# A change to a kernel

A Trainium2 kernel in raw Bass for eight cores. Each change is traced through the code before it is run; then its result is given, and at the end why.

## The inputs

From the reference program:

~~~python
kernel_name = 'mk_prb_d1_jaxref_1024_f3efc2'
def setup_inputs(seed: int = 0):
    np.random.seed(seed)
    _w = jnp.asarray
    def _L0_attn_setup():
        import jax, jax.numpy as jnp
        import numpy as np
        NUM_HEADS = 16
        DIM = 1024
        HARMONICS = 32
        B, L = (2, 2048)
        def holo_linear(x, basis, phase, amp):
            resonance = jnp.einsum('bli,hi->blh', x, basis)
            w = amp * jnp.cos(phase)
            return jnp.einsum('blh,oh->blo', resonance, w)
        key = jax.random.key(seed)
        ks = jax.random.split(key, 13)
        two_pi = 2.0 * np.pi
        def make_proj(k0, k1):
            basis = jax.random.normal(k0, (HARMONICS, DIM), dtype=jnp.float32)
            basis = basis / jnp.linalg.norm(basis, axis=1, keepdims=True)
            phase = jax.random.normal(k1, (DIM, HARMONICS), dtype=jnp.float32) * two_pi
            amp = jnp.ones((DIM, HARMONICS), dtype=jnp.float32) / HARMONICS
            return (basis, phase, amp)
        x = jax.random.normal(ks[0], (B, L, DIM), dtype=jnp.float32)
        bq, pq, aq = make_proj(ks[1], ks[2])
        bk, pk, ak = make_proj(ks[3], ks[4])
        bv, pv, av = make_proj(ks[5], ks[6])
        bo, po, ao = make_proj(ks[7], ks[8])
        return {'x': x, 'basis_q': bq, 'phase_q': pq, 'amp_q': aq, 'basis_k': bk, 'phase_k': pk, 'amp_k': ak, 'basis_v': bv, 'phase_v': pv, 'amp_v': av, 'basis_o': bo, 'phase_o': po, 'amp_o': ao}
    _L0_attn_in = _L0_attn_setup()
    def _L0_ffn_setup():
        import jax, jax.numpy as jnp
        import numpy as np
        B, S, D = (1, 2048, 1024)
        E, K, F = (8, 2, 1408)
        NS = 2
        SCALE = 2.5
        def _swiglu_mlp(x, wg, wu, wd):
            return jax.nn.silu(x @ wg) * (x @ wu) @ wd
        key = jax.random.key(seed)
        ks = jax.random.split(key, 8)
        s = 0.02
        return {'hidden_states': jax.random.normal(ks[0], (B, S, D), jnp.float32), 'gate_w': jax.random.normal(ks[1], (E, D), jnp.float32) * s, 'w_gate': jax.random.normal(ks[2], (E, D, F), jnp.float32) * s, 'w_up': jax.random.normal(ks[3], (E, D, F), jnp.float32) * s, 'w_down': jax.random.normal(ks[4], (E, F, D), jnp.float32) * s, 'sw_gate': jax.random.normal(ks[5], (D, F * NS), jnp.float32) * s, 'sw_up': jax.random.normal(ks[6], (D, F * NS), jnp.float32) * s, 'sw_down': jax.random.normal(ks[7], (F * NS, D), jnp.float32) * s}
    _L0_ffn_in = _L0_ffn_setup()
    _d = {
        "L0_attn_x": _L0_attn_in["x"],
        "L0_attn_basis_q": _L0_attn_in["basis_q"],
        "L0_attn_phase_q": _L0_attn_in["phase_q"],
        "L0_attn_amp_q": _L0_attn_in["amp_q"],
        "L0_attn_basis_k": _L0_attn_in["basis_k"],
        "L0_attn_phase_k": _L0_attn_in["phase_k"],
        "L0_attn_amp_k": _L0_attn_in["amp_k"],
        "L0_attn_basis_v": _L0_attn_in["basis_v"],
        "L0_attn_phase_v": _L0_attn_in["phase_v"],
        "L0_attn_amp_v": _L0_attn_in["amp_v"],
        "L0_attn_basis_o": _L0_attn_in["basis_o"],
        "L0_attn_phase_o": _L0_attn_in["phase_o"],
        "L0_attn_amp_o": _L0_attn_in["amp_o"],
        "L0_ffn_gate_w": _L0_ffn_in["gate_w"],
        "L0_ffn_w_gate": _L0_ffn_in["w_gate"],
        "L0_ffn_w_up": _L0_ffn_in["w_up"],
        "L0_ffn_w_down": _L0_ffn_in["w_down"],
        "L0_ffn_sw_gate": _L0_ffn_in["sw_gate"],
        "L0_ffn_sw_up": _L0_ffn_in["sw_up"],
        "L0_ffn_sw_down": _L0_ffn_in["sw_down"],
    }
    _x0 = _d["L0_attn_x"]
    _d["L0_attn_x"] = jax.random.normal(jax.random.fold_in(jax.random.key(seed), 1), (8, 2048, 1024), dtype=_x0.dtype)
    del _x0
    return _d
~~~

## The kernel

This version passes the check below. Parts that the changes do not touch are left out, as marked.

~~~python
import numpy as np
from contextlib import ExitStack
import concourse.bass as bass
import concourse.mybir as mybir
from concourse.bass_utils import run_bass_kernel_spmd
F32 = mybir.dt.float32
BF16 = mybir.dt.bfloat16
I32 = mybir.dt.int32
AF = mybir.ActivationFunctionType
ALU = mybir.AluOpType
AX = mybir.AxisListType.X
T = 2048
D = 1024
NC8 = 8
NT = 16
NTG = 4
NHEAD = 16
HARM = 32
E = 8
NFM = 11
# ... lines 21 to 26 left out
TWO_PI = 6.283185307179586
HALF_PI = 1.5707963267948966
INV_2PI = 1.0 / TWO_PI
PI_LO = 3.1415925
# ... lines 31 to 37 left out
CASTS = [(1, 4), (1, 5)] + [(e, j) for e in range(DIRECT, E) for j in range(WPIECES)]
SECOND = ((0, 1), (2, 3))
NG = NHEAD // 4
KEYS = [(qb, g, kc) for qb in range(NTG) for g in range(NG) for kc in range(NT)]
NKEY = len(KEYS)
NSTEP = 2 * NKEY
NUNIT = NFS * NTG
# ... lines 45 to 53 left out
def step_of(q):
    return min(s for s in range(NSTEP) if blocks_done(s) > q)
def units_at(s, part):
# ... lines 57 to 67 stand in the diff
    "dxa", "dxb", "t_dn", "v_o", "doa", "dob",
    "t_g", "t_u", "t_gt", "t_x0", "t_x1", "t_y", "a_si", "a_x0", "a_x1", "a_y",
    "v_g", "v_gt", "v_y", "d_g00", "d_g01", "d_g1", "d_g2", "g_scd",
# ... lines 71 to 73 left out
def build_nc():
    nc = bass.Bass("TRN2", target_bir_lowering=False)
    x_h = nc.dram_tensor("x", [T, D], F32, kind="ExternalInput")
    par_h = nc.dram_tensor("par", [128, NPAR], F32, kind="ExternalInput")
    w_gate_h = nc.dram_tensor("w_gate", [E, D, 1408], F32, kind="ExternalInput")
    w_up_h = nc.dram_tensor("w_up", [E, D, 1408], F32, kind="ExternalInput")
    w_down_h = nc.dram_tensor("w_down", [E, 1408, D], F32, kind="ExternalInput")
    sw_gate_h = nc.dram_tensor("sw_gate", [D, 2816], F32, kind="ExternalInput")
    sw_up_h = nc.dram_tensor("sw_up", [D, 2816], F32, kind="ExternalInput")
    sw_down_h = nc.dram_tensor("sw_down", [2816, D], F32, kind="ExternalInput")
    out_h = nc.dram_tensor("out", [T, D], F32, kind="ExternalOutput")
    xn_d = nc.dram_tensor("xn_d", [T, D], BF16, kind="Internal")
    wg_d = nc.dram_tensor("wg_d", [E, D, 1408], BF16, kind="Internal")
    wu_d = nc.dram_tensor("wu_d", [E, D, 1408], BF16, kind="Internal")
    wdn_d = nc.dram_tensor("wdn_d", [E, 1408, D], BF16, kind="Internal")
    def sb(name, shape, dtype, stack, side=None):
        if side is None:
            return stack.enter_context(nc.sbuf_tensor(name, shape, dtype))
        return stack.enter_context(nc.sbuf_tensor(name, shape, dtype, side=side))
    def pt(name, shape, dtype, stack):
        return stack.enter_context(nc.psum_tensor(name, shape, dtype))
    so = ExitStack()
    ident_bf = sb("ident_bf", [128, 128], BF16, so)
    ident_f = sb("ident_f", [128, 128], F32, so)
    onesrow = sb("onesrow", [1, 128], BF16, so)
    epsln = sb("epsln", [128, 1], F32, so)
    bias128 = sb("bias128", [128, 1], F32, so)
    triu = sb("triu", [128, 128], BF16, so)
    ones_sq = sb("ones_sq", [128, 128], BF16, so)
    ls_f = sb("ls_f", [128, MT * NV], F32, so)
    tok_f = sb("tok_f", [128, MT], F32, so)
    list_w = sb("list_w", [128, E * MT], F32, so)
    tok_idx = sb("tok_idx", [128, 128], I32, so)
    ntile = sb("ntile", [128, 8], I32, so)
# ... lines 108 to 114 stand in the diff
    w_bf = sb("w_bf", [128, 4 * 256], BF16, st1)
    w_am = sb("w_am", [32, 512], BF16, st1)
    basq = sb("basq", [128, NC8 * HARM], BF16, st1)
    bask4 = sb("bask4", [128, NC8 * 128], BF16, st1)
    baso4 = sb("baso4", [128, NC8 * 128], BF16, st1)
    rhs48 = sb("rhs48", [128, NC8 * 48], BF16, st1)
    par = sb("par_sb", [128, NPAR], F32, st1)
    iota2d = sb("iota2d", [128, 128], F32, st1)
# ... lines 123 to 132 stand in the diff
    mv = [sb(f"mv{b}", [128, 2], F32, st1) for b in range(2)]
    std = [sb(f"std{b}", [128, 1], F32, st1) for b in range(2)]
    rstd = [sb(f"rstd{b}", [128, 1], F32, st1) for b in range(2)]
    nbias = [sb(f"nbias{b}", [128, 1], F32, st1) for b in range(2)]
    resq = [sb(f"resq{b}", [HARM, 512], BF16, st1) for b in range(2)]
    colmax = sb("colmax", [128, 20], F32, st1)
# ... lines 139 to 145 stand in the diff
    mk1 = sb("mk1", [128, 128], F32, st1)
    mk2 = sb("mk2", [128, 128], F32, st1)
    idxB_all = sb("idxB_all", [128, 128], F32, st1)
# ... lines 149 to 170 left out
    p_th = [pt(f"p_th{b}", [128, 1024], BF16, st1p) for b in range(2)]
    p_tl = [pt(f"p_tl{b}", [128, 1024], BF16, st1p) for b in range(2)]
    p_q = [pt(f"p_q{b}", [128, 512], F32, st1p) for b in range(2)]
# ... lines 174 to 177 left out
    g_all = sb("g_all", [128, NFS * T], BF16, st_g)
    wd_a = sb("wd_a", [128, WDA * D], BF16, st_g)
    st_x = ExitStack()
    xnh_fm = sb("xnh_fm", [128, NC8 * T], BF16, st_x)
    st_x.close()
    wd_b = sb("wd_b", [128, (NFS - WDA) * D], BF16, st_g)
    sb("wd_rest", [128, NC8 * T - (NFS - WDA) * D], BF16, st_g)
# ... lines 185 to 188 left out
    qp = sb("qp", [128, NG * T], BF16, st_a)
# ... lines 190 to 298 left out
    def weight_piece(e, j):
        b = e % 2
        kind, dst, src = weight_rows(e, j, (w_gate_h, w_up_h, w_down_h) if (e, j) not in CASTS
                                     else (wg_d, wu_d, wdn_d))
        c0, c1 = dst
# ... lines 304 to 307 left out
    def weight_rows(e, j, tensors):
        kind = j // 2
        c0, c1 = ((0, 4), (4, 8), (0, 4), (4, 8), (0, 6), (6, NFM))[j]
# ... lines 311 to 315 left out
    def tensor_program(te, S):
# ... lines 317 to 360 left out
        def expert(e):
# ... lines 362 to 436 left out
            def short_tile():
# ... lines 438 to 465 left out
                for q, rows in ((0, 128), (1, 128), (2, 96)):
                    mm = te.transpose(p_gt[:, q * 128:q * 128 + rows],
                                      g_tm[k % 2][0:rows, q * 128:(q + 1) * 128],
                                      ident_bf[0:rows, 0:rows])
# ... lines 470 to 475 left out
                for f in range(NFM):
                    off = (f % 3) * 128 + 32 * (f // 3)
                    for h in range(4):
                        mm = te.matmul(p_y[0][32 * h:32 * h + 32, 0:256],
                                       gT[k % 2][:, off:off + SHORT],
                                       wed[b][:, f * D + h * 256:f * D + h * 256 + 256],
# ... lines 482 to 497 left out
            return tile, short_tile, rest
        counts = count_registers(te)
# ... lines 500 to 506 stand in the diff
                r0 = 64 * half
                for h in range(half, NHEAD, 2):
                    c = h // 2
                    te.matmul(p_q[0][0:32, h * 32:(h + 1) * 32],
                              w_bf[r0:r0 + 64, c * 32:(c + 1) * 32],
                              w_bf[r0:r0 + 64, 256 + c * 32:256 + (c + 1) * 32],
                              start=True, stop=True)
                for h in range(half, NHEAD, 2):
                    c, q = h // 2, 32 * (h % 4)
                    mm = te.matmul(p_q[1][q:q + 32, (h // 4) * 128:(h // 4 + 1) * 128],
                                   w_bf[r0:r0 + 64, 512 + c * 32:512 + (c + 1) * 32],
# ... lines 518 to 523 stand in the diff
            if i >= 2:
                te.wait_ge(S["v_lg"], i - 1)
            elif i == 0:
                te.wait_ge(S["v_params"], 1)
            for c in range(NC8):
                te.matmul(p_g8[i % 2][:, 0:48], xnh_fm[:, c * T + i * 128:c * T + i * 128 + 128],
                          rhs48[:, c * 48:(c + 1) * 48], start=(c == 0), stop=False)
            for c in range(NC8):
                mm = te.matmul(p_g8[i % 2][:, 0:8], xnl_t[i % 2][:, c * 128:(c + 1) * 128],
# ... lines 533 to 587 stand in the diff
            mm = te.transpose(p_g8[0][0:1, k * 128:(k + 1) * 128], cm2[:, k:k + 1], ident_f[:])
        mm.then_inc(S["t_cm"], 1)
        te.wait_ge(S["v_mval"], 1)
# ... lines 591 to 597 stand in the diff
            if s >= 2:
                te.wait_ge(S["a_exp"], s - 1)
            for j in range(2):
                r0 = 32 * (2 * pr + j)
                mm = te.matmul(p_s[pr][:, j * 512:(j + 1) * 512],
                               resk4[r0:r0 + 32, kc * 128:(kc + 1) * 128],
                               qp[r0:r0 + 32, g * T + qb * 512:g * T + qb * 512 + 512],
                               start=True, stop=True)
            mm.then_inc(S["t_st"], 1)
        def weighted_values(k):
# ... lines 608 to 611 left out
            for bank, lhs in ((p_pv[0], resv[:, kc * HARM:(kc + 1) * HARM]),
# ... lines 613 to 618 left out
        def gate_up_block(q):
            m, part = q // 4, q % 4
            f, tg = m // NTG, m % NTG
            b, f0 = (f // 2) % 2, (f % 2) * 128
            if part == 1 and m in LS_UNITS:
# ... lines 624 to 631 left out
            if part == 0:
# ... lines 633 to 664 left out
        for tg in range(NTG):
            if tg == 0:
                te.wait_ge(S["v_pv"], 2 * NTG * NG)
            else:
                te.wait_ge(S["a_ro"], tg)
            te.wait_ge(S["v_rn"], NG * (tg + 1))
# ... lines 671 to 705 left out
    def vector_program(v, S):
        own = 0
        def chain(inst):
            nonlocal own
            own += 1
            inst.then_inc(S["v_self"], 1)
        v.wait_ge(S["g_iota"], 1)
# ... lines 713 to 717 left out
        v.memset(ones_sq[:], 1.0).then_inc(S["v_const"], 1)
        def expert(e):
            k0 = e * MT
            def tile(t):
                k = k0 + t
                def glu(blk):
# ... lines 724 to 729 left out
                    v.scalar_tensor_tensor(g_tm[k % 2][:, f0:f0 + fn], silu[n % 2][:, 0:fn],
                                           list_w[:, k:k + 1],
                                           p_u[n % 2][:, 0:fn],
                                           ALU.mult, ALU.mult).then_inc(S["v_g"], 1)
# ... lines 734 to 751 left out
            def short_tile():
# ... lines 753 to 758 left out
                v.scalar_tensor_tensor(g_tm[k % 2][:, 0:384], silu[1][:, 0:384],
                                       w4[:, e:e + 1], p_u[1][:, 0:384],
                                       ALU.mult, ALU.mult).then_inc(S["v_g"], 3 * left)
# ... lines 762 to 779 left out
        def stats(i):
            b = i % 2
            v.wait_ge(S[f"dx{i % 4}"], 16 * (i // 4 + 1))
            chain(v.bn_stats(bst[b][:, 0:6], x_tm[i % 4][:, 0:512]))
            chain(v.bn_stats(bst[b][:, 6:12], x_tm[i % 4][:, 512:1024]))
            v.wait_ge(S["v_self"], own)
            v.bn_aggr(mv[b][:], bst[b][:]).then_inc(S["v_bn"], 1)
        def rstd_nbias(i):
            b = i % 2
            v.wait_ge(S["a_sd"], i + 1)
            if i >= 2:
                v.wait_ge(S["a_xn"], i - 1)
            chain(v.reciprocal(rstd[b][:], std[b][:]))
            v.wait_ge(S["v_self"], own)
            v.tensor_scalar(nbias[b][:], mv[b][:, 0:1], rstd[b][:], -1.0, ALU.mult,
# ... lines 795 to 822 stand in the diff
                            ALU.mult).then_inc(S["v_w"], 1)
# ... lines 824 to 843 stand in the diff
            v.tensor_copy(gt4[:], p_q[1][:, :]).then_inc(S["v_m"], 1)
        def logits_out(i):
            v.wait_ge(S["t_g8"], i + 1)
            v.tensor_reduce(lg_all[:, i * 8:(i + 1) * 8],
                            bass.AP(p_g8[i % 2], 0, [[512, 128], [1, 8], [8, 2]]), AX, ALU.add)
            v.tensor_copy(resv[:, i * HARM:(i + 1) * HARM],
                          p_g8[i % 2][:, 16:48]).then_inc(S["v_lg"], 1)
        def keys_out(tg):
            v.wait_ge(S["t_k"], tg + 1)
            v.tensor_copy(resk4[:, tg * 512:(tg + 1) * 512], p_q[0][:, :]).then_inc(S["v_k"], 1)
# ... lines 854 to 903 stand in the diff
        v.wait_ge(S["t_cm"], 1)
        chain(v.tensor_reduce(mrow[:, 0:2], p_g8[0][0:1, 0:256].rearrange("p (k t) -> p k t", k=2),
                              AX, ALU.max))
        v.wait_ge(S["v_self"], own)
        v.tensor_tensor(mval[:], mrow[:, 0:1], mrow[:, 1:2], ALU.mult).then_inc(S["v_mval"], 1)
        v.wait_ge(S["t_bb"], 1)
        v.tensor_single_scalar(bias128[:], p_g8[0][:, 256:257], -4.0,
                               ALU.mult).then_inc(S["v_bias"], 1)
# ... lines 912 to 916 left out
        def route_shift():
            v.wait_ge(S["v_lg"], NT)
            chain(v.tensor_reduce(m16[:], v3(lg_all), AX, ALU.max))
            v.wait_ge(S["v_self"], own)
            v.tensor_tensor(v3(s_all), v3(lg_all), b3(m16), ALU.subtract).then_inc(S["v_sub"], 1)
        def route_first():
            v.wait_ge(S["a_exps"], 1)
            chain(v.tensor_reduce(z16[:], v3(s_all), AX, ALU.add))
# ... lines 925 to 927 left out
            chain(v.tensor_tensor(v3(s_all), v3(s_all), b3(z16), ALU.mult))
            v.wait_ge(S["v_self"], own)
            chain(v.tensor_reduce(m16[:], v3(s_all), AX, ALU.max))
# ... lines 931 to 933 left out
            v.wait_ge(S["g_iota"], 2)
            chain(v.scalar_tensor_tensor(tmp_all[:], eq_all[:], -BIG, idxB_all[:],
                                         ALU.mult, ALU.add))
            v.wait_ge(S["v_self"], own)
            chain(v.tensor_reduce(a16[:], v3(tmp_all), AX, ALU.min))
# ... lines 939 to 941 left out
        def route_second():
            v.wait_ge(S["v_self"], own)
            chain(v.tensor_tensor(tmp_all[:], s_all[:], mk1[:], ALU.mult))
# ... lines 945 to 994 left out
        def route_pieces():
            v.wait_ge(S["g_iota"], 6)
# ... lines 997 to 1007 left out
        def route_slots():
            v.wait_ge(S["v_self"], own)
            v.wait_ge(S["g_iota"], 3)
# ... lines 1011 to 1043 left out
        def build_lists(e):
# ... lines 1045 to 1054 left out
            v.tensor_tensor(oh_v.ap().rearrange("p (i j v) -> p i j v", i=NT, j=MT),
# ... lines 1056 to 1058 left out
                            ALU.mult).then_inc(S["v_oh"], 1)
        def take_lists(e):
# ... lines 1061 to 1066 left out
            chain(v.scalar_tensor_tensor(tok_f[:], got[:, :, 1], 128.0, got[:, :, 0],
                                         ALU.mult, ALU.add))
            chain(v.tensor_tensor(w, got[:, :, 2], got[:, :, 3], ALU.add))
            v.wait_ge(S["v_self"], own)
            v.tensor_copy(tok_idx[:, e * MT:(e + 1) * MT], tok_f[:]).then_inc(S["v_idx"], 1)
            chain(v.tensor_tensor(w, w, got[:, :, 4], ALU.add))
        def swish(m):
# ... lines 1074 to 1077 left out
            v.scalar_tensor_tensor(hg[b][:], th[b][:], 1.0, p_f[0][:, :], ALU.add,
                                   ALU.mult).then_inc(S["v_h"], 1)
        def swiglu(m):
            b, f, tg = m % 2, m // NTG, m % NTG
            v.wait_ge(S["t_xu"], m + 1)
            v.wait_ge(S["v_h"], m + 1)
            v.scalar_tensor_tensor(
                bass.AP(g_all, (4 * tg * NFS + f) * 128, [[NFS * T, 128], [NFS * 128, 4], [1, 128]]),
                hg[b].ap().rearrange("p (i t) -> p i t", i=4), 0.5,
                p_f[1].ap().rearrange("p (i t) -> p i t", i=4), ALU.mult,
                ALU.mult).then_inc(S["v_gl"], 1)
# ... lines 1089 to 1094 left out
        def invert(n, part):
# ... lines 1096 to 1098 left out
            chain(v.reciprocal(rz[:, part * 128:part * 128 + 128],
                               z_sb[:, part * 128:part * 128 + 128]))
        def normalise(n):
            qb, g = n // NG, n % NG
            v.wait_ge(S["v_self"], own)
# ... lines 1104 to 1111 stand in the diff
                if k == 1:
                    take_group(n)
                elif 2 <= k < 6:
                    invert(n, k - 2)
                elif k == 6:
# ... lines 1117 to 1119 left out
            elif s == 2:
                route_first()
            elif s == 6:
                route_second()
            elif s == 10:
                route_counts()
            elif s == 14:
                route_weights()
            elif s == 18:
# ... lines 1129 to 1148 left out
        for i in range(NT):
# ... lines 1150 to 1153 left out
            v.wait_ge(S["t_dn"], i + 1)
            v.tensor_tensor(o4[b][:], x4[b][:], p_o[b][:, :], ALU.add).then_inc(S["v_o"], 1)
        load_counts(v, counts)
# ... lines 1157 to 1163 stand in the diff
                k = k0 + t
                if t == 0:
                    s.activation(mark_s[:, 4 * e:4 * e + 1], epsln[:], AF.Silu)
# ... lines 1167 to 1173 left out
                if t + 1 < MT:
# ... lines 1175 to 1177 left out
                    s.activation(xgT1[(t + 1) % 2][:], p_xt[:, :], AF.Copy).then_inc(S["a_x1"], 1)
                if t == 0 and e + 1 < E:
                    s.wait_ge(S["t_x0"], e + 2)
                    s.activation(xgT0[(e + 1) % 2][:], p_gt[:, :], AF.Copy).then_inc(S["a_x0"], 1)
# ... lines 1182 to 1184 left out
                elif e >= 1:
                    s.wait_ge(S["g_scd"], e)
                s.activation(y_sb[k % 2][:, 0:512], p_y[0][:, :], AF.Copy).then_inc(S["a_y"], 1)
            def short_tile():
# ... lines 1189 to 1191 left out
                s.activation(mark_s[:, 4 * e + 1:4 * e + 2], epsln[:],
# ... lines 1193 to 1199 left out
                for h in (0, 1):
                    cp = s.activation(y_sb[k % 2][0:32, h * 256:(h + 1) * 256],
                                      p_y[0][32 * h:32 * h + 32, 0:256], AF.Copy)
                cp.then_inc(S["a_y"], left)
            def rest(n, asked):
                left = MT - n
                if asked == n and left >= 1:
                    s.activation(mark_s[:, 4 * e + 1:4 * e + 2], epsln[:],
                                 AF.Copy).then_inc(S["a_si"], 3 * left)
                    s.activation(mark_s[:, 4 * e + 2:4 * e + 3], epsln[:],
                                 AF.Copy).then_inc(S["a_y"], left)
                if asked == n and left >= 2:
                    s.activation(mark_s[:, 4 * e + 3:4 * e + 4], epsln[:],
                                 AF.Copy).then_inc(S["a_x1"], left - 1)
            return tile, short_tile, rest
        counts = count_registers(s)
# ... lines 1216 to 1267 stand in the diff
            if k >= 4:
                s.wait_ge(S["t_pv"], k // 2 - 1)
            s.activation(p_sb[k % 4][:], p_s[k % 2][:, :], AF.Exp,
                         scale=0.125, bias=bias128[:]).then_inc(S["a_exp"], 1)
            if k == 1:
                s.wait_ge(S["v_sub"], 1)
                s.activation(s_all[:], s_all[:], AF.Exp).then_inc(S["a_exps"], 1)
            for m in units_at(k, 1):
# ... lines 1276 to 1278 left out
                s.activation(th[m % 2][:], p_f[0][:, :], AF.Tanh,
                             scale=0.5).then_inc(S["a_th"], 1)
        for tg in range(NTG):
            s.wait_ge(S["t_ro"], tg + 1)
            s.activation(reso4[:, tg * 512: tg * 512 + 512], p_pv[0][:, :],
                         AF.Copy).then_inc(S["a_ro"], 1)
# ... lines 1285 to 1287 left out
        s.activation(xgT0[0][:], p_gt[:, :], AF.Copy).then_inc(S["a_x0"], 1)
        for e in range(E):
            expert_tiles(s, e, counts[e], *expert(e))
    def gpsimd_program(g, S):
        g.iota(iota2d[:, :], [[1, 128]], channel_multiplier=-1,
               allow_small_or_imprecise_dtypes=True).then_inc(S["g_iota"], 1)
        g.iota(v3(idxB_all), [[0, 16], [1, 8]], base=int(BIG), channel_multiplier=0,
               allow_small_or_imprecise_dtypes=True).then_inc(S["g_iota"], 1)
        g.iota(v3(tokid), [[128, 16], [0, 8]], channel_multiplier=1,
               allow_small_or_imprecise_dtypes=True).then_inc(S["g_iota"], 1)
        val = vals.ap().rearrange("p (i e v) -> p i e v", i=NT, e=E)
        g.iota(val[:, :, :, 0], [[0, NT], [0, E]], channel_multiplier=1,
               allow_small_or_imprecise_dtypes=True).then_inc(S["g_iota"], 1)
        g.iota(val[:, :, :, 1], [[1, NT], [0, E]], channel_multiplier=0,
               allow_small_or_imprecise_dtypes=True).then_inc(S["g_iota"], 1)
        g.iota(iota_p[:, :], [[1, 128]], channel_multiplier=0,
               allow_small_or_imprecise_dtypes=True).then_inc(S["g_iota"], 1)
        def load_piece(e, j):
            dst, src = weight_piece(e, j)
            g.dma_start(dst, src).then_inc(S[f"dw{'gud'[j // 2]}{('_first', '_second')[e]}"], 16)
        def gather(dst, e, t, done):
            g.indirect_dma_start(dst[:, :], None, xn_d[:, :],
                                 bass.IndirectOffsetOnAxis(ap=slot_col(tok_idx, e, t), axis=0)
                                 ).then_inc(S[done], 16)
        def expert(e):
# ... lines 1313 to 1317 left out
            def tile(t):
# ... lines 1319 to 1337 left out
                g.indirect_dma_start(
                    out_h[:, :], bass.IndirectOffsetOnAxis(ap=slot_col(tok_idx, e, t), axis=0),
                    y_sb[k % 2][:, :], None, compute_op=ALU.add).then_inc(S[f"d_sc_{e}"], 16)
            def short_tile():
# ... lines 1342 to 1345 left out
                g.indirect_dma_start(
# ... lines 1347 to 1349 left out
                    compute_op=ALU.add).then_inc(S[f"d_sc_{e}"], 16)
# ... lines 1351 to 1373 left out
                            src[:, p * 256:(p + 1) * 256].rearrange("(c p) f -> p c f", p=128)
                            ).then_inc(S[f"dws{b}"], 16)
        def load_down(dst, f0, f1):
# ... lines 1377 to 1389 stand in the diff
            elif i == 9:
                load_pair(1)
        def cast_piece(n):
            e, j = CASTS[n]
            kind, _, src = weight_rows(e, j, (w_gate_h, w_up_h, w_down_h))
            _, _, dst = weight_rows(e, j, (wg_d, wu_d, wdn_d))
            g.dma_start(dst, src).then_inc(S["d_cast"], 16)
# ... lines 1397 to 1406 left out
        load_down(wd_b[:, 0:7 * D], WDA, WDA + 7)
        load_down(wd_b[:, 7 * D:14 * D], WDA + 7, NFS)
        g.wait_ge(S["v_rn"], NTG * NG)
        g.wait_ge(S["t_ro"], NTG)
        for j in range(4):
            load_piece(0, j)
        g.wait_ge(S["t_dn"], 4)
        for j in (4, 5):
# ... lines 1415 to 1422 stand in the diff
        gather(xg0[1], 1, 0, "d_g01")
        load_counts(g, counts)
# ... lines 1425 to 1427 left out
        gather(xgr[1], 0, 3, "d_gr1_0")
        gather(xgr[0], 0, 4, "d_gr0_0")
# ... lines 1430 to 1441 stand in the diff
                             ).then_inc(S[f"dx{i % 4}"], 16)
        sy.wait_ge(S["t_xu"], NUNIT)
        for i in range(2):
            sy.dma_start(x4[i][:, :], x_h[i * 128:(i + 1) * 128, :]
                         ).then_inc(S["dxa"] if i == 0 else S["dxb"], 16)
        for i in range(NT):
            b = i % 2
            sy.wait_ge(S["v_o"], i + 1)
            if i + 2 < NT:
                sy.dma_start(x4[b][:, :], x_h[(i + 2) * 128:(i + 3) * 128, :]
                             ).then_inc(S["dxa"] if b == 0 else S["dxb"], 16)
            sy.dma_start(out_h[i * 128:(i + 1) * 128, :], o4[b][:, :]
                         ).then_inc(S["doa"] if b == 0 else S["dob"], 16)
        sy.wait_ge(S["doa"], 16 * (NT // 2))
        sy.wait_ge(S["dob"], 16 * (NT // 2))
        sy.wait_ge(S["d_cast"], 16 * len(CASTS))
        for j in (4, 5):
            dst, src = weight_piece(1, j)
            sy.dma_start(dst, src).then_inc(S["dwd_second"], 16)
        for e in range(DIRECT, E):
            sy.wait_ge(S["t_y"], 2 * MT * (e - 1))
            for j in range(WPIECES):
                dst, src = weight_piece(e, j)
                sy.dma_start(dst, src).then_inc(S[f"dw{'gud'[j // 2]}{e % 2}"], 16)
    with ExitStack() as st_sem:
        S = {nm: st_sem.enter_context(nc.semaphore(nm)) for nm in SEM_NAMES}
        with nc.Block() as block:
# ... lines 1469 to 1472 left out
            block.sync(lambda sy: sync_program(sy, S))
# ... lines 1474 to 1508 left out
~~~

## The check

Each version is built for the chip and then run in the instruction-level simulator with its race detector on. The run must end, and the outputs must be finite and agree with the reference within bounds. A version can fail by a data race, a semaphore race, a deadlock, NaN or inf, wrong values, a read of memory that it has not written, or a refusal by the build. The simulator fills memory that was never written with NaN and refuses most reads of bytes that still belong to an earlier tile.

## Change 1, to the kernel above

~~~diff
--- before.py
+++ after.py
@@ -57,11 +57,11 @@
     return [q // 4 for q in range(blocks_done(s - 1), blocks_done(s)) if q % 4 == part]
 C_BQ, C_BK, C_BV, C_BO, C_GW, C_PH, C_AM, NPAR = 0, 256, 512, 768, 1024, 1088, 2112, 3136
 SEM_NAMES = (
-    "g_iota", "d_par", "v_self", "v_const", "v_cwred", "a_sin", "v_params", "v_w",
+    "g_iota", "d_par", "d_ph", "g_self", "v_turns", "g_cw", "v_self", "v_const", "a_sin", "v_params", "v_w",
     "t_m", "v_m", "dx0", "dx1", "dx2", "dx3", "v_bn", "a_sd", "v_nb", "a_xn", "v_xnh", "g_xnl",
-    "dxn0", "dxn1",
+    "dxn0", "dxn1", "dxn2", "dxn3",
     "t_th", "t_tl", "a_fm", "a_xl", "t_g8", "v_lg", "t_k", "v_k", "t_rq", "a_rq",
-    "t_qp", "a_qp", "v_cm", "t_cm", "v_mval", "t_bb", "v_bias",
+    "t_qp", "a_qp", "v_qp", "g_cm", "v_cm", "t_cm", "v_mval", "t_bb", "v_bias",
     "v_sub", "a_exps", "v_mask", "t_rk", "v_rk", "v_nt", "v_oh", "t_ls", "v_ls", "v_idx",
     "t_st", "a_exp", "t_pv", "v_pv", "v_rn", "t_ro", "a_ro",
     "dws0", "dws1", "dwd", "t_xg", "a_th", "v_h", "t_xu", "v_gl",
@@ -108,7 +108,7 @@
     short_f = sb("short_f", [128, 16], F32, so)
     w4 = sb("w4", [128, E], F32, so)
     mark_v = sb("mark_v", [1, 3 * E], F32, so)
-    mark_s = sb("mark_s", [128, 4 * E + 1], F32, so)
+    mark_s = sb("mark_s", [128, 4 * E + 2], F32, so)
     w_bd = sb("w_bd", [128, D], BF16, so)
     reso4 = sb("reso4", [128, T], BF16, so)
     st1 = ExitStack()
@@ -123,10 +123,11 @@
     cw_t = sb("cw_t", [128, 1024], F32, st1)
     cw_k = sb("cw_k", [128, 1024], I32, st1)
     cw_f = sb("cw_f", [128, 1024], F32, st1)
+    cw_y = sb("cw_y", [128, 1024], F32, st1)
     gwd = sb("gwd", [128, 64], F32, st1)
     x_tm = [sb(f"x_tm{b}", [128, D], F32, st1) for b in range(4)]
     xn_f = [sb(f"xn_f{b}", [128, D], F32, st1) for b in range(2)]
-    xnh_tm = [sb(f"xnh_tm{b}", [128, D], BF16, st1) for b in range(2)]
+    xnh_tm = [sb(f"xnh_tm{b}", [128, D], BF16, st1) for b in range(4)]
     xnl_tm = [sb(f"xnl_tm{b}", [128, D], BF16, st1) for b in range(2)]
     xnl_t = [sb(f"xnl_t{b}", [128, D], BF16, st1) for b in range(2)]
     bst = [sb(f"bst{b}", [128, 12], F32, st1) for b in range(2)]
@@ -139,7 +140,7 @@
     cm2 = sb("cm2", [128, 2], F32, st1)
     mrow = sb("mrow", [1, 4], F32, st1)
     mval = sb("mval", [1, 1], BF16, st1)
-    sb("scratch_end", [128, 8448], BF16, st1)
+    sb("scratch_end", [128, 4352], BF16, st1)
     lg_all = sb("lg_all", [128, 128], F32, st1)
     s_all = sb("s_all", [128, 128], F32, st1)
     eq_all = sb("eq_all", [128, 128], F32, st1)
@@ -500,7 +501,6 @@
         far_tiles(te, counts, expert)
         def head_matrices():
             te.wait_ge(S["v_w"], 1)
-            te.wait_ge(S["v_k"], 1)
             for half in range(2):
                 if half == 1:
                     te.wait_ge(S["t_m"], 1)
@@ -518,6 +518,22 @@
                                    baso4[r0:r0 + 64, c * 128:(c + 1) * 128],
                                    start=True, stop=True)
                 mm.then_inc(S["t_m"], 1)
+        def high_transposes(i):
+            te.wait_ge(S["v_xnh"], i + 1)
+            if i >= 2:
+                te.wait_ge(S["a_fm"], i - 1)
+            for c in range(NC8):
+                mm = te.transpose(p_th[i % 2][:, c * 128:(c + 1) * 128],
+                                  xnh_tm[i % 4][:, c * 128:(c + 1) * 128], ident_bf[:])
+            mm.then_inc(S["t_th"], 1)
+        def low_transposes(i):
+            te.wait_ge(S["g_xnl"], i + 1)
+            if i >= 2:
+                te.wait_ge(S["a_xl"], i - 1)
+            for c in range(NC8):
+                mm = te.transpose(p_tl[i % 2][:, c * 128:(c + 1) * 128],
+                                  xnl_tm[i % 2][:, c * 128:(c + 1) * 128], ident_bf[:])
+            mm.then_inc(S["t_tl"], 1)
         def logits_and_v(i):
             te.wait_ge(S["a_fm"], i + 1)
             te.wait_ge(S["a_xl"], i + 1)
@@ -533,55 +549,62 @@
                                rhs48[:, c * 48:c * 48 + 8], start=False, stop=(c == NC8 - 1))
             mm.then_inc(S["t_g8"], 1)
         def project_k(tg):
-            if tg >= 1:
-                te.wait_ge(S["a_qp"], 4 * tg - 1)
+            te.wait_ge(S["a_fm"], 4 * tg + 4)
+            if tg == 0:
+                te.wait_ge(S["v_m"], 1)
+            else:
+                te.wait_ge(S["a_qp"], 2 * tg)
             for c in range(NC8):
                 mm = te.matmul(p_q[0][:, :], bask4[:, c * 128:(c + 1) * 128], fm(xnh_fm, c, tg),
                                start=(c == 0), stop=(c == NC8 - 1))
             mm.then_inc(S["t_k"], 1)
         def project_q(tg):
+            te.wait_ge(S["a_fm"], 4 * tg + 4)
             if tg == 0:
                 te.wait_ge(S["v_m"], 2)
             else:
-                te.wait_ge(S["a_qp"], 4 * tg)
+                te.wait_ge(S["v_qp"], 2 * tg)
             for c in range(NC8):
                 mm = te.matmul(p_q[1][0:HARM, :], basq[:, c * HARM:(c + 1) * HARM],
                                fm(xnh_fm, c, tg), start=(c == 0), stop=(c == NC8 - 1))
             mm.then_inc(S["t_rq"], 1)
+        def queries(tg, pair):
             te.wait_ge(S["a_rq"], tg + 1)
-            te.wait_ge(S["v_k"], tg + 1)
-            for g in range(NG):
-                if g >= 2:
-                    te.wait_ge(S["a_qp"], 4 * tg + g - 1)
+            for g in (2 * pair, 2 * pair + 1):
+                if g == 0:
+                    te.wait_ge(S["v_k"], tg + 1)
+                elif g == 2:
+                    te.wait_ge(S["a_qp"], 2 * tg + 1)
+                elif g == 3:
+                    te.wait_ge(S["v_qp"], 2 * tg + 1)
                 te.matmul(p_q[g % 2][:, :], w_am[:, g * 128:(g + 1) * 128], resq[tg % 2][:, :],
                           start=True, stop=True).then_inc(S["t_qp"], 1)
+        def tokens_done(j):
+            if j == 4:
+                head_matrices()
+            if j >= 5 and j % 4 == 1:
+                project_k(j // 4 - 1)
+            elif j >= 6 and j % 4 == 2:
+                project_q(j // 4 - 1)
+            elif j >= 7 and j % 4 == 3:
+                queries(j // 4 - 1, 0)
+            elif j >= 8 and j % 4 == 0:
+                queries(j // 4 - 2, 1)
         for i in range(NT):
-            b = i % 2
-            te.wait_ge(S["v_xnh"], i + 1)
-            if i >= 2:
-                te.wait_ge(S["a_fm"], i - 1)
-            for c in range(NC8):
-                mm = te.transpose(p_th[b][:, c * 128:(c + 1) * 128],
-                                  xnh_tm[b][:, c * 128:(c + 1) * 128], ident_bf[:])
-            mm.then_inc(S["t_th"], 1)
-            te.wait_ge(S["g_xnl"], i + 1)
-            if i >= 2:
-                te.wait_ge(S["a_xl"], i - 1)
-            for c in range(NC8):
-                mm = te.transpose(p_tl[b][:, c * 128:(c + 1) * 128],
-                                  xnl_tm[b][:, c * 128:(c + 1) * 128], ident_bf[:])
-            mm.then_inc(S["t_tl"], 1)
+            high_transposes(i)
             if i >= 1:
-                logits_and_v(i - 1)
-            if i >= 4 and i % 4 == 0:
-                project_k(i // 4 - 1)
-            if i == 6:
-                head_matrices()
-            if i >= 7 and i % 4 == 3:
-                project_q((i - 7) // 4)
-        logits_and_v(NT - 1)
+                low_transposes(i - 1)
+            if i >= 3:
+                logits_and_v(i - 3)
+            tokens_done(i)
+        low_transposes(NT - 1)
+        tokens_done(NT)
         project_k(NTG - 1)
         project_q(NTG - 1)
+        for i in range(NT - 3, NT):
+            logits_and_v(i)
+        queries(NTG - 1, 0)
+        queries(NTG - 1, 1)
         te.wait_ge(S["v_cm"], 1)
         te.wait_ge(S["v_lg"], NT)
         for k in range(2):
@@ -591,7 +614,6 @@
         te.matmul(p_g8[0][:, 256:257], onesrow[:], mval[:],
                   start=True, stop=True).then_inc(S["t_bb"], 1)
         te.wait_ge(S["v_bias"], 1)
-        te.wait_ge(S["a_qp"], NG * NTG)
         def scores(s):
             qb, g, kc = KEYS[s // 2]
             pr = s % 2
@@ -795,28 +817,12 @@
                             ALU.mult).then_inc(S["v_nb"], 1)
         P = par[:, C_PH:C_PH + 1024]
         def cos_turns():
-            v.wait_ge(S["d_par"], 16)
+            v.wait_ge(S["d_ph"], 16)
             chain(v.tensor_scalar(cw_t[:], P, HALF_PI, INV_2PI, ALU.add, ALU.mult))
             v.wait_ge(S["v_self"], own)
             chain(v.tensor_copy(cw_k[:], cw_t[:]))
             v.wait_ge(S["v_self"], own)
-            chain(v.tensor_copy(cw_f[:], cw_k[:]))
-            chain(v.tensor_single_scalar(cw_t[:], P, HALF_PI, ALU.add))
-        def cos_reduce():
-            v.wait_ge(S["v_self"], own)
-            chain(v.scalar_tensor_tensor(cw_t[:], cw_f[:], -TWO_PI, cw_t[:], ALU.mult, ALU.add))
-            v.wait_ge(S["v_self"], own)
-            chain(v.tensor_single_scalar(cw_f[:], cw_t[:], PI_LO, ALU.is_gt))
-            v.wait_ge(S["v_self"], own)
-            chain(v.scalar_tensor_tensor(cw_t[:], cw_f[:], -TWO_PI, cw_t[:], ALU.mult, ALU.add))
-        def cos_clamp():
-            v.wait_ge(S["v_self"], own)
-            chain(v.tensor_single_scalar(cw_f[:], cw_t[:], -PI_LO, ALU.is_lt))
-            v.wait_ge(S["v_self"], own)
-            chain(v.scalar_tensor_tensor(cw_t[:], cw_f[:], TWO_PI, cw_t[:], ALU.mult, ALU.add))
-            v.wait_ge(S["v_self"], own)
-            v.tensor_scalar(cw_t[:], cw_t[:], PI_LO, -PI_LO, ALU.min,
-                            ALU.max).then_inc(S["v_cwred"], 1)
+            v.tensor_single_scalar(cw_f[:], cw_k[:], -TWO_PI, ALU.mult).then_inc(S["v_turns"], 1)
         def cos_weights():
             v.wait_ge(S["a_sin"], 1)
             v.tensor_tensor(w_bf[:], cw_f[:], par[:, C_AM:C_AM + 1024],
@@ -824,20 +830,23 @@
         def col(c0, n):
             return par[:, c0:c0 + NC8 * n].rearrange("p (c h) -> p c h", c=NC8)
         rhs_v = rhs48.ap().rearrange("p (c h) -> p c h", c=NC8)
-        def bases():
-            v.wait_ge(S["d_par"], 16)
-            chain(v.tensor_copy(rhs_v[:, :, 0:8], col(C_GW, 8)))
-            v.tensor_copy(rhs_v[:, :, 16:48], col(C_BV, HARM))
-            v.tensor_copy(basq[:], par[:, C_BQ:C_BQ + 256])
-            for dst, c0 in ((bask4, C_BK), (baso4, C_BO)):
+        def bases(part):
+            if part == 0:
+                v.wait_ge(S["d_par"], 32)
+                chain(v.tensor_copy(rhs_v[:, :, 0:8], col(C_GW, 8)))
+                v.tensor_copy(rhs_v[:, :, 16:48], col(C_BV, HARM))
+                v.wait_ge(S["v_self"], own)
+                chain(v.tensor_tensor(gwd.ap().rearrange("p (c h) -> p c h", c=NC8), col(C_GW, 8),
+                                      rhs_v[:, :, 0:8], ALU.subtract))
+                v.wait_ge(S["v_self"], own)
+                v.tensor_copy(rhs_v[:, :, 8:16],
+                              gwd.ap().rearrange("p (c h) -> p c h", c=NC8)
+                              ).then_inc(S["v_params"], 1)
+                v.tensor_copy(basq[:], par[:, C_BQ:C_BQ + 256])
+            else:
+                dst, c0 = ((baso4, C_BO), (bask4, C_BK))[part - 1]
                 v.tensor_copy(dst.ap().rearrange("p (c r h) -> p c r h", c=NC8, r=4),
                               bass.AP(par, c0, [[NPAR, 128], [HARM, NC8], [0, 4], [1, HARM]]))
-            v.wait_ge(S["v_self"], own)
-            chain(v.tensor_tensor(gwd.ap().rearrange("p (c h) -> p c h", c=NC8), col(C_GW, 8),
-                                  rhs_v[:, :, 0:8], ALU.subtract))
-            v.wait_ge(S["v_self"], own)
-            v.tensor_copy(rhs_v[:, :, 8:16],
-                          gwd.ap().rearrange("p (c h) -> p c h", c=NC8)).then_inc(S["v_params"], 1)
         def matrices_out():
             v.wait_ge(S["t_m"], 2)
             v.tensor_copy(w_am[:], p_q[0][0:32, :]).then_inc(S["v_m"], 1)
@@ -854,50 +863,68 @@
             v.wait_ge(S["v_k"], tg + 1)
             chain(v.tensor_reduce(colmax[:, 16 + tg:17 + tg], resk4[:, tg * 512:(tg + 1) * 512],
                                   AX, ALU.max, apply_absolute_value=True))
-        def query_max(tg):
-            for g in range(NG):
-                v.wait_ge(S["a_qp"], 4 * tg + g + 1)
-                chain(v.tensor_reduce(colmax[:, 4 * tg + g:4 * tg + g + 1],
-                                      qp[:, g * T + tg * 512:g * T + tg * 512 + 512],
-                                      AX, ALU.max, apply_absolute_value=True))
+        def query_out(tg, g):
+            v.wait_ge(S["t_qp"], 4 * tg + g + 1)
+            v.tensor_copy(qp[:, g * T + tg * 512:g * T + tg * 512 + 512],
+                          p_q[g % 2][:, :]).then_inc(S["v_qp"], 1)
+        def query_max(tg, g):
+            if g % 2 == 0:
+                v.wait_ge(S["a_qp"], 2 * tg + g // 2 + 1)
+            else:
+                v.wait_ge(S["v_qp"], 2 * tg + g // 2 + 1)
+            chain(v.tensor_reduce(colmax[:, 4 * tg + g:4 * tg + g + 1],
+                                  qp[:, g * T + tg * 512:g * T + tg * 512 + 512],
+                                  AX, ALU.max, apply_absolute_value=True))
+        cos_turns()
         stats(0)
         rstd_nbias(0)
         for i in range(NT):
-            b = i % 2
-            if i >= 2:
-                v.wait_ge(S["t_th"], i - 1)
-                v.wait_ge(S["g_xnl"], i - 1)
-                v.wait_ge(S[f"dxn{b}"], 16 * (i // 2))
+            if i >= 4:
+                v.wait_ge(S["t_th"], i - 3)
+                v.wait_ge(S["g_xnl"], i - 3)
+                v.wait_ge(S[f"dxn{i % 4}"], 16 * (i // 4))
             v.wait_ge(S["v_nb"], i + 1)
-            v.tensor_scalar(xnh_tm[b][:], x_tm[i % 4][:], rstd[b][:], nbias[b][:], ALU.mult,
-                            ALU.add).then_inc(S["v_xnh"], 1)
+            v.tensor_scalar(xnh_tm[i % 4][:], x_tm[i % 4][:], rstd[i % 2][:], nbias[i % 2][:],
+                            ALU.mult, ALU.add).then_inc(S["v_xnh"], 1)
             if i + 1 < NT:
                 stats(i + 1)
-            if i == 1:
-                bases()
-            elif i == 2:
-                cos_turns()
-            elif i == 3:
-                cos_reduce()
-            elif i == 4:
-                cos_clamp()
-            elif i == 5:
-                cos_weights()
-            if i >= 2:
-                logits_out(i - 2)
-            if i >= 5 and i % 4 == 1:
-                keys_out(i // 4 - 1)
-            if i == 6:
-                matrices_out()
+            if i >= 8 and i % 4 == 0:
+                query_out(i // 4 - 2, 1)
             if i >= 9 and i % 4 == 1:
-                query_max((i - 9) // 4)
+                query_out(i // 4 - 2, 3)
+            if i >= 4:
+                logits_out(i - 4)
             if i + 1 < NT:
                 rstd_nbias(i + 1)
-        logits_out(NT - 2)
-        logits_out(NT - 1)
-        query_max(NTG - 2)
+            if i < 2:
+                bases(i)
+            elif i == 3:
+                cos_weights()
+                bases(2)
+            elif i == 5:
+                matrices_out()
+            if i >= 6 and i % 4 == 2:
+                keys_out(i // 4 - 1)
+            if i >= 10 and i % 4 == 2:
+                query_max(i // 4 - 2, 0)
+                query_max(i // 4 - 2, 1)
+            if i >= 11 and i % 4 == 3:
+                query_max(i // 4 - 2, 2)
+                query_max(i // 4 - 2, 3)
+        query_out(NTG - 2, 1)
+        logits_out(NT - 4)
+        query_out(NTG - 2, 3)
+        for g in range(NG):
+            query_max(NTG - 2, g)
         keys_out(NTG - 1)
-        query_max(NTG - 1)
+        for i in range(NT - 3, NT):
+            logits_out(i)
+        query_out(NTG - 1, 1)
+        query_max(NTG - 1, 0)
+        query_out(NTG - 1, 3)
+        query_max(NTG - 1, 1)
+        query_max(NTG - 1, 2)
+        query_max(NTG - 1, 3)
         v.wait_ge(S["v_self"], own)
         chain(v.tensor_reduce(cm2[:, 0:1], colmax[:, 0:16], AX, ALU.max))
         v.tensor_reduce(cm2[:, 1:2], colmax[:, 16:20], AX, ALU.max).then_inc(S["v_cm"], 1)
@@ -1104,8 +1131,8 @@
             v.wait_ge(S["t_pv"], NT * (n + 1))
             v.tensor_tensor(qp[:, g * T + qb * 512:g * T + qb * 512 + 512], r_sb[:], rz[:],
                             ALU.mult).then_inc(S["v_rn"], 1)
-        v.wait_ge(S["dxn0"], 128)
-        v.wait_ge(S["dxn1"], 128)
+        for b in range(4):
+            v.wait_ge(S[f"dxn{b}"], 64)
         for s in range(NSTEP + 8):
             n, k = (s - 32) // 32, (s - 32) % 32
             if n >= 0:
@@ -1157,7 +1184,6 @@
         for e in range(E):
             expert_tiles(v, e, counts[e], *expert(e))
     def scalar_program(s, S):
-        s.dma_start(par[:, :], par_h[:, :]).then_inc(S["d_par"], 16)
         def expert(e):
             k0 = e * MT
             def tile(t):
@@ -1216,52 +1242,65 @@
         far_tiles(s, counts, expert)
         s.wait_ge(S["v_const"], 1)
         s.activation(mark_s[:, 4 * E:4 * E + 1], epsln[:], AF.Sqrt)
-        def evict(i):
-            b = i % 2
+        def high_out(i):
             s.wait_ge(S["t_th"], i + 1)
             s.activation(xnh_fm.ap().rearrange("p (c t) -> p c t", c=NC8)
                          [:, :, i * 128:(i + 1) * 128],
-                         p_th[b].ap().rearrange("p (c t) -> p c t", c=NC8),
+                         p_th[i % 2].ap().rearrange("p (c t) -> p c t", c=NC8),
                          AF.Copy).then_inc(S["a_fm"], 1)
+        def low_out(i):
             s.wait_ge(S["t_tl"], i + 1)
             if i >= 2:
                 s.wait_ge(S["t_g8"], i - 1)
-            s.activation(xnl_t[b][:], p_tl[b][:, :], AF.Copy).then_inc(S["a_xl"], 1)
-        def queries_out(tg):
+            s.activation(xnl_t[i % 2][:], p_tl[i % 2][:, :], AF.Copy).then_inc(S["a_xl"], 1)
+        def projected_out(tg):
             s.wait_ge(S["t_rq"], tg + 1)
             if tg >= 2:
                 s.wait_ge(S["t_qp"], 4 * (tg - 1))
             s.activation(resq[tg % 2][:], p_q[1][0:HARM, :], AF.Copy).then_inc(S["a_rq"], 1)
-            for g in range(NG):
-                s.wait_ge(S["t_qp"], 4 * tg + g + 1)
-                s.activation(qp[:, g * T + tg * 512:g * T + tg * 512 + 512], p_q[g % 2][:, :],
-                             AF.Copy).then_inc(S["a_qp"], 1)
+        def query_out(tg, g):
+            s.wait_ge(S["t_qp"], 4 * tg + g + 1)
+            s.activation(qp[:, g * T + tg * 512:g * T + tg * 512 + 512], p_q[g % 2][:, :],
+                         AF.Copy).then_inc(S["a_qp"], 1)
         def std_dev(i):
             s.wait_ge(S["v_bn"], i + 1)
             if i >= 2:
                 s.wait_ge(S["v_nb"], i - 1)
             s.activation(std[i % 2][:], mv[i % 2][:, 1:2], AF.Sqrt,
                          bias=epsln[:]).then_inc(S["a_sd"], 1)
+        def query_step(j):
+            if j >= 7 and j % 4 == 3:
+                projected_out(j // 4 - 1)
+            elif j >= 8 and j % 4 == 0:
+                query_out(j // 4 - 2, 0)
+            elif j >= 9 and j % 4 == 1:
+                query_out(j // 4 - 2, 2)
         std_dev(0)
         for i in range(NT):
-            b = i % 2
             s.wait_ge(S["v_nb"], i + 1)
             if i >= 2:
                 s.wait_ge(S["g_xnl"], i - 1)
-            s.activation(xn_f[b][:], x_tm[i % 4][:], AF.Identity, scale=rstd[b][:],
-                         bias=nbias[b][:]).then_inc(S["a_xn"], 1)
+            s.activation(xn_f[i % 2][:], x_tm[i % 4][:], AF.Identity, scale=rstd[i % 2][:],
+                         bias=nbias[i % 2][:]).then_inc(S["a_xn"], 1)
+            if i >= 1:
+                high_out(i - 1)
             if i + 1 < NT:
                 std_dev(i + 1)
-            if i >= 1:
-                evict(i - 1)
-            if i == 4:
-                s.wait_ge(S["v_cwred"], 1)
+            if i == 2:
+                s.wait_ge(S["g_cw"], 1)
                 s.activation(cw_f[:], cw_t[:], AF.Sin, scale=-1.0).then_inc(S["a_sin"], 1)
-            if i >= 8 and i % 4 == 0:
-                queries_out((i - 8) // 4)
-        evict(NT - 1)
-        queries_out(NTG - 2)
-        queries_out(NTG - 1)
+            query_step(i)
+            if i >= 2:
+                low_out(i - 2)
+        high_out(NT - 1)
+        query_step(NT)
+        low_out(NT - 2)
+        query_step(NT + 1)
+        low_out(NT - 1)
+        projected_out(NTG - 1)
+        query_out(NTG - 1, 0)
+        query_out(NTG - 1, 2)
+        s.activation(mark_s[:, 4 * E + 1:4 * E + 2], epsln[:], AF.Exp)
         s.wait_ge(S["v_bias"], 1)
         for k in range(NSTEP):
             s.wait_ge(S["t_st"], k + 1)
@@ -1377,13 +1416,31 @@
             g.dma_start(dst.rearrange("p (c f) -> p c f", c=f1 - f0),
                         sw_down_h[f0 * 128:f1 * 128, :].rearrange("(c p) f -> p c f", p=128)
                         ).then_inc(S["dwd"], 16)
+        own_g = 0
+        def link(inst):
+            nonlocal own_g
+            own_g += 1
+            inst.then_inc(S["g_self"], 1)
+        g.wait_ge(S["d_ph"], 16)
+        link(g.tensor_single_scalar(cw_y[:], par[:, C_PH:C_PH + 1024], HALF_PI, ALU.add))
+        g.wait_ge(S["g_self"], own_g)
+        g.wait_ge(S["v_turns"], 1)
+        link(g.tensor_tensor(cw_t[:], cw_f[:], cw_y[:], ALU.add))
+        g.wait_ge(S["g_self"], own_g)
+        link(g.tensor_scalar(cw_f[:], cw_t[:], PI_LO, -TWO_PI, ALU.is_gt, ALU.mult))
+        link(g.tensor_scalar(cw_y[:], cw_t[:], -PI_LO, TWO_PI, ALU.is_lt, ALU.mult))
+        g.wait_ge(S["g_self"], own_g)
+        link(g.tensor_tensor(cw_t[:], cw_t[:], cw_f[:], ALU.add))
+        g.wait_ge(S["g_self"], own_g)
+        link(g.tensor_tensor(cw_t[:], cw_t[:], cw_y[:], ALU.add))
+        g.wait_ge(S["g_self"], own_g)
+        g.tensor_scalar(cw_t[:], cw_t[:], PI_LO, -PI_LO, ALU.min, ALU.max).then_inc(S["g_cw"], 1)
         for i in range(NT):
-            b = i % 2
             g.wait_ge(S["v_xnh"], i + 1)
             g.wait_ge(S["a_xn"], i + 1)
             if i >= 2:
                 g.wait_ge(S["t_tl"], i - 1)
-            g.tensor_tensor(xnl_tm[b][:], xn_f[b][:], xnh_tm[b][:],
+            g.tensor_tensor(xnl_tm[i % 2][:], xn_f[i % 2][:], xnh_tm[i % 4][:],
                             ALU.subtract).then_inc(S["g_xnl"], 1)
             if i == 6:
                 load_pair(0)
@@ -1415,8 +1472,8 @@
             load_piece(0, j)
         g.wait_ge(S["t_dn"], 8)
         g.wait_ge(S["v_idx"], E)
-        g.wait_ge(S["dxn0"], 128)
-        g.wait_ge(S["dxn1"], 128)
+        for b in range(4):
+            g.wait_ge(S[f"dxn{b}"], 64)
         gather(xg0[0], 0, 0, "d_g00")
         gather(xgn[1], 0, 1, "d_g1")
         gather(xgn[2], 0, 2, "d_g2")
@@ -1430,12 +1487,17 @@
         for e in range(E):
             expert_tiles(g, e, counts[e], *expert(e))
     def sync_program(sy, S):
-        for i in range(4):
+        sy.dma_start(par[:, C_PH:C_AM], par_h[:, C_PH:C_AM]).then_inc(S["d_ph"], 16)
+        for i in range(2):
+            sy.dma_start(x_tm[i][:, :], x_h[i * 128:(i + 1) * 128, :]).then_inc(S[f"dx{i}"], 16)
+        for lo, hi in ((0, C_PH), (C_AM, NPAR)):
+            sy.dma_start(par[:, lo:hi], par_h[:, lo:hi]).then_inc(S["d_par"], 16)
+        for i in range(2, 4):
             sy.dma_start(x_tm[i][:, :], x_h[i * 128:(i + 1) * 128, :]).then_inc(S[f"dx{i}"], 16)
         for i in range(NT):
             sy.wait_ge(S["v_xnh"], i + 1)
-            sy.dma_start(xn_d[i * 128:(i + 1) * 128, :], xnh_tm[i % 2][:, :]
-                         ).then_inc(S[f"dxn{i % 2}"], 16)
+            sy.dma_start(xn_d[i * 128:(i + 1) * 128, :], xnh_tm[i % 4][:, :]
+                         ).then_inc(S[f"dxn{i % 4}"], 16)
             if i + 4 < NT:
                 sy.wait_ge(S["a_xn"], i + 1)
                 sy.dma_start(x_tm[i % 4][:, :], x_h[(i + 4) * 128:(i + 5) * 128, :]
~~~

### Trace

1. Hunks in order.
- Semaphores: `v_cwred` goes. `d_ph`, `g_self`, `v_turns`, `g_cw`, `dxn2`, `dxn3`, `v_qp` and `g_cm` come.
- SBUF: `mark_s` gains a column, `cw_y` is new, `xnh_tm` has four slots, `scratch_end` shrinks.
- Tensor: `v_k` leaves `head_matrices`. Low transposes lag by 1, logits by 3, and k/q/query steps spread over tokens (`p_th`, `p_tl`, `p_q`, `p_g8`). The `a_qp` wait before scores goes.
- Vector: `cos_turns` moves first, reduction leaves, `bases` is split, and odd query groups are evicted here.
- Scalar: even groups, reordered outputs, an extra Exp mark.
- GpSimd: cosine reduction. Sync: `par` arrives in three pieces.

2. Space. `cw_y` adds 4096 B and two `xnh_tm` slots add 2*2048 B, so 8192 B. `scratch_end` loses (8448-4352)*2 = 8192 B. `lg_all` and later keep their offsets. Column 33 of 34 is in bounds. The full total and some of the overlaying tensors are left out.

3. `par`. `d_ph` covers [1088,2112), and the two `d_par` pieces cover [0,1088) and [2112,3136). Two DMAs in flight share `d_par`: could a partial count pass? The only wait is for 32, their full sum. `cos_weights` reads C_AM at i=3, after `bases(0)` waited 32. Complete.

4. Cosine chain. Vector writes `cw_t`, `cw_k` and `cw_f` with waits on `own`, then increments `v_turns`. GpSimd writes `cw_y` (own_g 1), waits 1 and `v_turns`, and writes `cw_t` (2). After wait 2, `cw_f` and `cw_y` are rewritten (3, 4); their old readers finished at 2. Wait 4, add, wait 5, add, wait 6, clamp, `g_cw`. Every same-engine RAW has a completion wait, which the Trainium skill's GPSIMD page asks for when another core wrote the data. The Sin overwrites `cw_f` only after `g_cw`, behind its last reader.

5. Values. Both comparisons now use the same `cw_t`. Can t need both corrections? No, since t > PI_LO excludes t < -PI_LO. t-2pi may land a hair under -PI_LO, and the clamp `PI_LO, -PI_LO, ALU.min, ALU.max` takes it. The product -2pi*k is rounded at small k only. All operands are fp32 or int32 in SBUF, none in PSUM.

6. Bases. `v_params` follows all three parts of `rhs48`. `basq` is copied after `v_params`, but `project_q(0)` waits `v_m` 2, a later Vector increment. `baso4` (i=1) precedes `v_w` (i=3). `bask4` (i=3, after `v_w`) precedes `v_m` 1 (i=5), which `project_k(0)` waits for. Vector is a strict FIFO.

7. Removed `v_k` in `head_matrices`. It runs at j=4, before `project_k(0)` at j=5, so it is the first writer of `p_q`. `matrices_out` reads both banks: `v_m` 1 frees bank 0 for `project_k(0)`, `v_m` 2 frees bank 1 for `project_q(0)`.

8. `p_q` for tg=0. k: Vector reads at i=6, `v_k` 1. q: Scalar reads at 7, `a_rq` 1. Queries at te 7: g=0 waits `v_k` 1, g=1 follows `a_rq` 1. te 8: g=2 waits `a_qp` 1 (group 0), g=3 waits `v_qp` 1 (group 1). te 9: `project_k(1)` waits `a_qp` 2, group 2 out. te 10: `project_q(1)` waits `v_qp` 2, group 3 out. For tg=2 the values are a_qp 4, v_qp 4, then 5 and 5. `resq` slot 0 is reused behind `t_qp` 4. Each bank has one reader between writes, so Scalar and Vector do not meet in a bank.

9. Four `xnh_tm` slots. At i=4 Vector waits `t_th` 1, `g_xnl` 1 and `dxn0` 16, so all three readers of slot 0 are covered. At i=15: 12, 12 and `dxn3` 48. The final count is 4*16 = 64, matching both loops. `rstd` and `nbias` keep `a_xn`, and `xnl_t` keeps `t_g8`.

10. Deadlock at the start? Scalar i=2 needs `g_xnl` 1, behind the GpSimd chain, which needs only `d_ph` and `v_turns`. Vector i=3 needs `a_sd` 5: Scalar i=3 first needs `t_th` 3, available from te i=2. Vector i=4 `logits_out(0)` needs te i=3, which needs `a_xl` 1 from Scalar i=2. te 4 waits `v_w` from Vector i=3, behind `a_sin`. No cycle.

11. Middle trip, 8. te 8 needs `v_xnh` 9, `v_lg` 4 (Vector 7), `a_qp` 1 and `v_qp` 1. Vector 8 writes xnh(8), runs stats(9), then needs only `t_qp` 2 from te 7. Scalar 8 needs `v_bn` 10 from that stats(9). It progresses.

12. Tail. te after the loop: `queries(2,1)` needs `a_qp` 5 (`query_step(16)`) and `v_qp` 5 (Vector's first tail line). `project_k(3)` needs `a_qp` 6 from `query_step(17)`, which follows `low_out(14)`, needing `t_g8` 13 from te 15. `project_q(3)` needs `v_qp` 6, after `logits_out(12)`, also te 15. logits(13) then releases `low_out(15)` (`t_g8` 14), giving `a_xl` 16 for logits(15). `queries(3,*)` needs `a_rq` 4, `v_k` 4, `a_qp` 7, `v_qp` 7. Vector evicts (3,1) before awaiting `a_qp` 8, so nothing circles.

13. Removed `a_qp` wait before scores. `v_cm` follows `query_max(3,2)` with `a_qp` 8 and `query_max(3,3)` with `v_qp` 8. `p_s` may reuse banks of `p_th`, `p_tl` or `p_q`; `a_fm` 16 and `a_xl` 16 were waited in logits(15), and `p_q` readers are behind `v_cm`.

14. Overlays. `xnh_tm` now occupies a wider, shifted range read by Sync's DMAs. Vector's later writes sit behind the four `dxn` waits of 64. Whether Scalar's `p_sb` or an early weight load overlays that range is in lines left out.

15. Weighing. No printed line gives a fault. The riskiest new access is the split eviction of `p_q`, closed by `te.wait_ge(S["v_qp"], 2 * tg + 1)` and its `a_qp` partners. The remaining risk is the unseen overlay of step 14. The forecast is a pass.

Verdict before the run: it passes the check (chance of passing: 82 in 100).

### Result

The version passed the check. It also gave the right result on a Trainium2 chip.

## Why change 1 passed

A near version was refused by the build:

~~~text
ValueError: I-37167: Engine Pool is invalid for TensorScalarPtr instruction. Must be DVE. A scalar_tensor_tensor runs only on the Vector engine (DVE), and the compiler refuses the program. Use nc.vector.scalar_tensor_tensor
  line 1540, in kernel: _NC_CACHE = build_nc()
  line 1533, in build_nc: block.gpsimd(lambda g: gpsimd_program(g, S))
  line 1533, in <lambda>: block.gpsimd(lambda g: gpsimd_program(g, S))
  line 1427, in gpsimd_program: link(g.scalar_tensor_tensor(cw_t[:], cw_f[:], -TWO_PI, cw_y[:], ALU.mult, ALU.add))
~~~

From that version to this one:

~~~diff
--- before.py
+++ after.py
@@ -502,5 +502,4 @@
         def head_matrices():
             te.wait_ge(S["v_w"], 1)
-            te.wait_ge(S["v_k"], 1)
             for half in range(2):
                 if half == 1:
@@ -824,5 +823,5 @@
             chain(v.tensor_copy(cw_k[:], cw_t[:]))
             v.wait_ge(S["v_self"], own)
-            v.tensor_copy(cw_f[:], cw_k[:]).then_inc(S["v_turns"], 1)
+            v.tensor_single_scalar(cw_f[:], cw_k[:], -TWO_PI, ALU.mult).then_inc(S["v_turns"], 1)
         def cos_weights():
             v.wait_ge(S["a_sin"], 1)
@@ -1133,4 +1132,6 @@
             v.tensor_tensor(qp[:, g * T + qb * 512:g * T + qb * 512 + 512], r_sb[:], rz[:],
                             ALU.mult).then_inc(S["v_rn"], 1)
+        for b in range(4):
+            v.wait_ge(S[f"dxn{b}"], 64)
         for s in range(NSTEP + 8):
             n, k = (s - 32) // 32, (s - 32) % 32
@@ -1425,5 +1426,5 @@
         g.wait_ge(S["g_self"], own_g)
         g.wait_ge(S["v_turns"], 1)
-        link(g.scalar_tensor_tensor(cw_t[:], cw_f[:], -TWO_PI, cw_y[:], ALU.mult, ALU.add))
+        link(g.tensor_tensor(cw_t[:], cw_f[:], cw_y[:], ALU.add))
         g.wait_ge(S["g_self"], own_g)
         link(g.tensor_scalar(cw_f[:], cw_t[:], PI_LO, -TWO_PI, ALU.is_gt, ALU.mult))
~~~

Moving the cosine reduction to GpSimd could break most easily on which operations that engine may run. The near version formed k times `-TWO_PI` plus `cw_y` with `g.scalar_tensor_tensor(...)`. Its message names the rule: "Engine Pool is invalid for TensorScalarPtr instruction. Must be DVE". The rule comes from the message.

This version splits the work. Vector multiplies in `v.tensor_single_scalar(cw_f[:], cw_k[:], -TWO_PI, ALU.mult)` before `v_turns`, and GpSimd only adds with `g.tensor_tensor(cw_t[:], cw_f[:], cw_y[:], ALU.add)`. The remaining two-operation forms there are `g.tensor_scalar` with two immediates, which this build accepted.

The near version also kept `te.wait_ge(S["v_k"], 1)` in `head_matrices`, called at j=4. From the code, `v_k` 1 needs `t_k` 1 from `project_k(0)` at j=5, later on the same Tensor queue. That wait could never be met. This is not run, because the build refused first. Here the wait is gone, and `project_k(0)` waits for `v_m` 1 before it overwrites `p_q[0]`.

The trace in hindsight. The forecast was right. Steps 4, 7, 8 and 12 carry it: the `g_self` waits, the `p_q` hand-offs and the tail hold on recount.

Step 5 is false in "rounded at small k only": rounding is not confined to small k, and k = 1, 2 or 4 adds none. It checked operand memory, not whether GpSimd may run each operation, so it would not have caught the near version's fault.

Step 11 is false in "then needs only `t_qp` 2": Vector 8 also awaits `t_g8` 5 (te 7), `a_sd` 10 (Scalar 8) and `a_xn` 8 (Scalar 7). All are reachable.

Step 14 rested on left-out lines and step 13's bank reuse on a guess; the pass shows no fault from either.

To carry over. When arithmetic moves from Vector to GpSimd, check each operation against what that engine may run, as well as the operands' memory and waits; `scalar_tensor_tensor` is refused there. When a producer is moved later on a queue, check that no earlier wait on that queue still depends on it.
